# A change to a kernel

A Trainium2 kernel in raw Bass. Each change is traced through the code before it is run; then its result is given, and at the end why.

## The inputs

From the reference program:

~~~python
kernel_name = 'mk_prb_d2_jaxref_r8_40acb0'
~~~

The reference program's inputs, by name, type and shape:

~~~text
L0_attn_x: float32 [4, 512, 128]
L0_attn_W_disp: float32 [128, 256]
L0_attn_W_val: float32 [128, 128]
L0_attn_rel_pos_emb: float32 [64, 16]
L0_attn_W_strain: float32 [16, 16]
L0_attn_W_pos: float32 [16, 16]
L0_attn_W_bond: float32 [16, 1]
L0_attn_W_dmg: float32 [16, 16]
L0_attn_b_dmg: float32 [16]
L0_attn_W_dmg_out: float32 [16, 1]
L0_attn_b_dmg_out: float32 [1]
L0_attn_W_cproj: float32 [128, 128]
L0_ffn_scale: float32 [128]
L0_ffn_gate_w: float32 [16, 128]
L0_ffn_gate_b: float32 [16]
L0_ffn_mlp1_w: float32 [16, 256, 128]
L0_ffn_mlp1_b: float32 [16, 256]
L0_ffn_mlp2_w: float32 [16, 128, 128]
L0_ffn_mlp2_b: float32 [16, 128]
L1_attn_w_qkv: float32 [128, 384]
L1_attn_w_out: float32 [128, 128]
L1_ffn_rw1: float32 [128, 512]
L1_ffn_rb1: float32 [512]
L1_ffn_rw2: float32 [512, 8]
L1_ffn_rb2: float32 [8]
L1_ffn_W1: float32 [8, 128, 512]
L1_ffn_b1: float32 [8, 512]
L1_ffn_W2: float32 [8, 512, 128]
L1_ffn_b2: float32 [8, 128]
~~~

## The kernel

This version passes the check below. Parts that the changes do not touch are left out, as marked.

~~~python
from contextlib import ExitStack
import concourse.bass as bass
from concourse import mybir
F32 = mybir.dt.float32
F32R = mybir.dt.float32r
ALU = mybir.AluOpType
ACT = mybir.ActivationFunctionType
AX = mybir.AxisListType
P = 128
B, T, C = 4, 512, 128
NT = T // P
TT = B * NT
H0, BD, HS = 16, 16, 8
WIN = 64
G = 2
HG = H0 // G
PAD = WIN - 1
TP = PAD + T + 1
JQ = WIN // 4
E0, K0, I0 = 16, 4, 128
LIMIT, ALPHA = 7.0, 1.702
# ... lines 22 to 28 left out
RING = 4
# ... lines 30 to 34 left out
        self.sem, self.n = sem, 0
    def inc(self, instruction, by=1):
# ... lines 37 to 43 left out
def dram_rows(tensor, offset, dims):
    return bass.AP(tensor=tensor.tensor, offset=tensor.offset + offset, ap=dims)
def build(nc, t_in, out):
    ctx = ExitStack()
    with ctx:
        def sb(name, shape, dt=F32, where=ctx):
            return where.enter_context(nc.sbuf_tensor(name, shape, dt))
        def psum(name, shape, where=ctx):
            return where.enter_context(nc.psum_tensor(name, shape, F32))
        def sem(name):
            return ctx.enter_context(nc.semaphore(name))
# ... lines 55 to 72 stand in the diff
        last = v.max(m8[:, t, :], scores[:, t, :])
    link(last)
    full = [P, n, n_exp]
    kth = m8[:, :, k - 1:k].to_broadcast(full)
# ... lines 77 to 79 left out
    src, dst = eq, c0
    step = 1
    while step < n_exp:
        v.tensor_copy(dst[:, :, 0:step], src[:, :, 0:step])
        link(v.tensor_tensor(dst[:, :, step:], src[:, :, step:], src[:, :, :n_exp - step], ALU.add))
        src, dst = dst, (c1 if dst is c0 else c0)
# ... lines 86 to 90 left out
    link(v.tensor_tensor(gt[:], gt[:], dst[:], ALU.add))
    v.tensor_tensor(route[:], scores[:], m8[:, :, 0:1].to_broadcast(full), ALU.subtract).then_inc(exp_ready, 1)
    v.wait_ge(exp_done, 1)
    link(v.tensor_tensor(route[:], route[:], gt[:], ALU.mult))
# ... lines 95 to 103 stand in the diff
    w2T = sb("w2T", [P, E0, C], F32, l0)
    b1T = sb("b1T", [P, E0], F32, l0)
    wad = sb("wad", [P, G, 2, P], F32, l0)
    PT = sb("PT", [P, WIN], F32, l0)
# ... lines 108 to 110 left out
    bdo = sb("bdo", [P, 1], F32, l0)
    wval = sb("wval", [P, C], F32, l0)
    lones = sb("lones", [P, 4, 32], F32, l0)
    DHL = sb("DHL", [P, 2, B, TP], F32R, l0)
# ... lines 115 to 127 stand in the diff
        b1r = sb("b1r", [E0, 2 * I0], F32, su)
        wdisp = sb("wdisp", [P, G, P], F32, su)
        wdispT = sb("wdispT", [P, G, P], F32, su)
# ... lines 131 to 152 left out
        c1 = sb("c1", [P, TT, E0], F32, su)
        small = sb("small", [P, 2, TT], F32, su)
        S = [psum(f"su{i}", [P, 512], su) for i in range(8)]
        block = su.enter_context(nc.Block())
# ... lines 157 to 163 stand in the diff
        misc_pe, misc_sb, mlp_pe, mlp_sb = sem("misc_pe"), sem("misc_sb"), sem("mlp_pe"), sem("mlp_sb")
        mzt_pe, mzt_sb, gT_sb, sT_pe = sem("mzt_pe"), sem("mzt_sb"), sem("gT_sb"), sem("sT_pe")
        @block.sync
        def _(sp):
            for b in range(B):
                sp.dma_start(X[:, NT * b:NT * b + NT, :], x[:, NT * b:NT * b + NT, :]).then_inc(d_x[b], 16)
            wd = t_in["L0_attn_W_disp"]
            with nc.allow_non_contiguous_dma(reason="small weights"):
                sp.dma_start(wdisp[:], wd.rearrange("k (g n) -> k g n", g=G)).then_inc(d_attn_w, 16)
                for s, n in enumerate(("L0_attn_W_strain", "L0_attn_W_dmg")):
                    sp.dma_start(wrep[:, s, :], dram_rows(t_in[n], 0, [[0, HG], [BD, BD], [1, BD]])).then_inc(d_attn_w, 16)
                for s, n in enumerate(("L0_attn_W_bond", "L0_attn_W_dmg_out")):
                    sp.dma_start(wcol[:, s:s + 1], dram_rows(t_in[n], 0, [[0, HG], [1, BD], [1, 1]])).then_inc(d_attn_w, 16)
                sp.dma_start(bdmg[:], dram_rows(t_in["L0_attn_b_dmg"], 0, [[0, HG], [1, BD], [1, 1]])).then_inc(d_attn_w, 16)
                sp.dma_start(bdo[:], dram_rows(t_in["L0_attn_b_dmg_out"], 0, [[0, P], [1, 1]])).then_inc(d_attn_w, 16)
                sp.dma_start(rel[:], t_in["L0_attn_rel_pos_emb"]).then_inc(d_attn_w, 16)
                sp.dma_start(wpos[:], dram_rows(t_in["L0_attn_W_pos"], 0, [[BD, BD], [0, HG], [1, BD]])).then_inc(d_attn_w, 16)
                sp.dma_start(wval[:], t_in["L0_attn_W_val"]).then_inc(d_attn_w, 16)
                for half in range(2):
                    sp.dma_start(wcp[64 * half:64 * half + 64, :, :],
                                 t_in["L0_attn_W_cproj"].rearrange("(g r) n -> r g n", g=G)).then_inc(d_attn_w, 16)
                sp.dma_start(gw[:], t_in["L0_ffn_gate_w"]).then_inc(d_gate_w, 16)
                sp.dma_start(gb[:], dram_rows(t_in["L0_ffn_gate_b"], 0, [[0, P], [1, E0]])).then_inc(d_gate_w, 16)
                sp.dma_start(scl[:], dram_rows(t_in["L0_ffn_scale"], 0, [[1, P], [1, 1]])).then_inc(d_gate_w, 16)
# ... lines 188 to 199 stand in the diff
            link(pool.memset(ident[:], 0.0))
            pool.affine_select(out=ident[:], in_=ident[:], compare_op=ALU.not_equal, fill=1.0, base=0,
                               pattern=[[-1, P]], channel_multiplier=1).then_inc(const_ready, 1)
            pool.memset(nhalf[:], -0.5)
# ... lines 204 to 206 left out
            pool.affine_select(out=mask8[:], in_=mask8[:], compare_op=ALU.is_ge, fill=0.0, base=BD - 1,
                               pattern=[[BD, HG]], channel_multiplier=-1).then_inc(const_ready, 1)
# ... lines 209 to 214 left out
            pool.tensor_copy(mt2[:], mt[:].rearrange("t (q j) -> t q j", j=4).unsqueeze(2).to_broadcast([WIN, JQ, 32, 4])
                             ).then_inc(mt_ready, 1)
            pool.wait_ge(ss_ready, 1)
            link(pool.tensor_scalar(r2[:], ss[:], 1.0 / C, EPS, ALU.mult, ALU.add))
            pool.tensor_tensor(r2[:], r2[:], nhalf[:], ALU.pow).then_inc(r2_ready, 1)
            link(pool.memset(lones[:], 0.0))
            for hh in range(4):
                last = pool.memset(lones[:, hh, 8 * hh:8 * hh + 8], 1.0)
            link(last)
# ... lines 224 to 230 stand in the diff
            for b in range(B):
                v.wait_ge(d_x[b], 16)
                for t in range(NT * b, NT * b + NT):
                    last = v.bn_stats(stats[:, t, :], X[:, t, :])
# ... lines 235 to 277 left out
        def _(act):
# ... lines 279 to 294 left out
            for i in range(0, 4):
                act.wait_ge(mlp_pe, i + 1)
                dst, e = (w1T, 4 * i) if i < 4 else (w2T, 4 * i - 16)
                act.activation(dst[:, e:e + 4, :].rearrange("p e c -> p (e c)"), S[6 + i % 2][:, :], ACT.Copy,
                               scale=1.0 if i < 4 else (LIMIT + 1.0) / 2).then_inc(mlp_sb, 1)
            act.wait_ge(exp_ready, 1)
            act.activation(route[:], route[:], ACT.Exp).then_inc(exp_done, 1)
            for i in range(4, 8):
                act.wait_ge(mlp_pe, i + 1)
                dst, e = (w1T, 4 * i) if i < 4 else (w2T, 4 * i - 16)
                act.activation(dst[:, e:e + 4, :].rearrange("p e c -> p (e c)"), S[6 + i % 2][:, :], ACT.Copy,
                               scale=1.0 if i < 4 else (LIMIT + 1.0) / 2).then_inc(mlp_sb, 1)
# ... lines 307 to 310 left out
        def _(pe):
# ... lines 312 to 347 left out
            for i in range(8):
                if i == 2:
                    pe.wait_ge(gT_sb, 1)
                    pe.wait_ge(misc_sb, 2)
                    for n in range(NT):
                        last = pe.transpose(S[0][:, P * n:P * n + P], gscT[:, P * n:P * n + P], ident[:])
                    last.then_inc(sT_pe, 1)
# ... lines 355 to 361 stand in the diff
                src, e = (w1r, 4 * i) if i < 4 else (w2r, 4 * i - 16)
                for n in range(4):
                    last = pe.transpose(S[6 + i % 2][:, P * n:P * n + P], src[:, e + n, :], ident[:])
                last.then_inc(mlp_pe, 1)
            pe.wait_ge(mt_ready, 1)
            pe.wait_ge(mlp_sb, 8)
            for i in range(4):
                if i >= 2:
                    pe.wait_ge(mzt_sb, i - 1)
                for n in range(4):
                    last = pe.transpose(S[6 + i % 2][:, WIN * n:WIN * n + WIN],
                                        mt2[:, 4 * i + n, :, :].rearrange("t n j -> t (n j)"), ident[0:WIN, 0:WIN])
                last.then_inc(mzt_pe, 1)
    items_reduced, banks_free = sem("items_reduced"), sem("banks_free")
    strain_ready, gelu_done, th_ready = sem("strain_ready"), sem("gelu_done"), sem("th_ready")
# ... lines 377 to 393 stand in the diff
            PH = psum(f"PH{g}", [P, T], lp)
            PY = psum(f"PY{g}", [P, 4, C], lp)
            block = lp.enter_context(nc.Block())
            N0 = g * WIN
            Q0 = g * JQ
            U0 = g * 32
# ... lines 400 to 408 left out
            def _(pool):
                if g == 0:
                    pool.sem_inc(items_reduced, RING)
                    pool.sem_inc(banks_free, 2)
                    pool.sem_inc(y_used, 1)
                    pool.sem_inc(xg_ready, 1)
                def stage(it):
                    pool.tensor_copy(w1s[:], w1T[:, bass.ds(HG * g + it, 1), :]).then_inc(w1_staged, 1)
# ... lines 417 to 423 stand in the diff
                def item(n, j, t0):
                    slot = n % RING
                    v.wait_ge(items_reduced, N0 + j + 1)
                    for s, extra in ((0, PT[:, bass.ds(j, 1)]), (1, bdmg[:, 0:1])):
                        if s == 0 or n not in PE_ITEMS:
                            ins = v.scalar_tensor_tensor(out=ring[:, slot, s, :, t0:T], in0=AD[:, s, :, bass.ds(j + t0, T - t0)],
                                                         scalar=extra, in1=AD[:, s, :, PAD + t0:PAD + T],
                                                         op0=ALU.add, op1=ALU.subtract)
                    ins.then_inc(strain_ready, 1)
# ... lines 433 to 437 left out
                def glu_in(c, it, u):
                    v.wait_ge(h_ready, u + 1)
                    v.tensor_scalar(xg[:, c % 2, :], PH[:], b1T[:, bass.ds(HG * g + it, 1)], LIMIT,
# ... lines 441 to 447 stand in the diff
                    for i in range(4):
                        a = ACC[:, 4 * c + i, :]
                        ins = v.scalar_tensor_tensor(out=a, in0=PY[:, i, :], scalar=route[:, 4 * c + i, bass.ds(HG * g + it, 1)],
# ... lines 451 to 480 stand in the diff
                v.wait_ge(dh_ready, g + 1)
                v.tensor_tensor(DHL[:, 1], AD[:, 1], DHL[:, 0].bitcast(F32), ALU.subtract).then_inc(dl_ready, 1)
                item(1, 1, 32)
# ... lines 484 to 486 left out
            def _(act):
                def gelu(n, it, t0):
                    j, slot = 8 * it + n, n % RING
                    act.wait_ge(strain_ready, N0 + j + 1)
                    if n not in PE_ITEMS:
                        tiles = ring[:, slot, :, :, t0:T]
                        act.activation(tiles, tiles, ACT.Gelu).then_inc(gelu_done, 1)
                        return
                    f = 2 * (NPE * (D0 + it) + PE_ITEMS.index(n))
                    act.wait_ge(sd_ready, f + 1)
                    act.activation(ring[:, slot, 1, 0:2, t0:T], SD[:, :, t0:T], ACT.Gelu, bias=bdmg[:, 0:1]).then_inc(sd_taken, 1)
                    tiles = ring[:, slot, 0, :, t0:T]
                    act.activation(tiles, tiles, ACT.Gelu)
                    act.wait_ge(sd_ready, f + 2)
                    act.activation(ring[:, slot, 1, 2:4, t0:T], SD[:, :, t0:T], ACT.Gelu, bias=bdmg[:, 0:1]).then_inc(gelu_done, 1)
                def tanh(par, q, t0):
                    act.wait_ge(items_reduced, RING + N0 + 4 * q + 4)
                    act.activation(Z[:, bass.ds(q, 1), t0:T].rearrange("p o t -> p (o t)"), LG[:, par, 1, t0:T], ACT.Tanh,
# ... lines 505 to 525 stand in the diff
                act.copy(DHL[:, 0], AD[:, 1]).then_inc(dh_ready, 1)
                gelu(0, 0, 32)
                runs(act, body)
            @block.tensor
            def _(pe):
                def reduce(n, j, q, t0):
                    slot, par = n % RING, (n // 4) % 2
# ... lines 533 to 535 left out
                    for s in range(2):
                        for b in range(B):
                            mm = pe.matmul(LG[32 * b:32 * b + 32, par, s, t0:T], lred[:, s, n % 4, :], ring[:, slot, s, b, t0:T],
                                           start=(n % 4 == 0), stop=(n % 4 == 3))
                    mm.then_inc(items_reduced, 1)
                def strain(n, it, half, t0):
# ... lines 542 to 547 left out
                    for part in range(2):
                        for i in range(2):
                            mm = pe.matmul(SD[:, i, t0:T], eyes[:, 1, :], DHL[:, part, 2 * half + i, PAD + t0:PAD + T],
                                           start=False, stop=(part == 1))
                    mm.then_inc(sd_ready, 1)
                def hidden(c, u, staged):
                    pe.wait_ge(w1_staged, staged)
                    pe.wait_ge(xg_ready, u + 1)
                    pe.matmul(PH[:], w1s[:], tT[:, c, :], start=True, stop=True).then_inc(h_ready, 1)
                def expert_out(c, it, u):
                    pe.wait_ge(s_ready, u + 1)
                    pe.wait_ge(y_used, u + 1)
                    for i in range(4):
                        mm = pe.matmul(PY[:, i, :], xg[:, c % 2, P * i:P * i + P], w2T[:, bass.ds(HG * g + it, 1), :].rearrange("p o c -> p (o c)"),
# ... lines 562 to 568 stand in the diff
                    reduce(1, j + 1, 2 * it, t0)
# ... lines 570 to 639 stand in the diff
                        v.tensor_copy(wtT[:, 4 * i:4 * i + 4, :], W[i % 2][:]).then_inc(band_dve, 1)
# ... lines 641 to 668 stand in the diff
                    m = M0 + ti
                    act.wait_ge(vw_pe, m + 1)
                    act.wait_ge(vp_zero, g + 1)
                    act.wait_ge(nd_pe, m)
                    for hh in range(4):
                        ins = act.copy(vp[:, :, hh:HG:4, 8 * hh:8 * hh + 8],
                                       W[2][:].rearrange("p a c -> p (a c)").rearrange("p (n h e) -> p n h e", n=8, e=HS)[:, :, hh:HG:4, :])
                    ins.then_inc(vw_sb, 1)
# ... lines 677 to 715 stand in the diff
                        for n in range(4):
                            mm = pe.transpose(W[i % 2][:, n, :], wide[:, par, 4 * i + n, :], ident[:])
                        mm.then_inc(band_pe, 1)
                    pe.wait_ge(band_act, 4 * m + 4)
                    pe.wait_ge(band_dve, 4 * m + 4)
                    pe.wait_ge(vw_sb, m + 1)
                    pe.wait_ge(att_ready, m)
                    for bb in range(2):
                        for hh in range(4):
                            for t4 in range(4):
                                b, qd = 2 * bb + t4 // 2, t4 % 2
                                n = HG * b + 4 * qd + hh
                                pe.matmul(W[3][32 * t4:32 * t4 + 32, bb, :], lones[:, hh, :], wtT[:, n, :],
                                          start=(hh == 0), stop=(hh == 3))
                    for bb in range(2):
                        for k in range(2):
                            for hh in range(4):
                                for t4 in range(4):
                                    b, qd = 2 * bb + t4 // 2, t4 % 2
                                    n = HG * b + 4 * qd + hh
                                    mm = pe.matmul(W[3][32 * t4:32 * t4 + 32, 2 + bb, 64 * k:64 * k + 64],
# ... lines 737 to 754 stand in the diff
    b1c = sb("b1c", [P, E1, FQ], F32, l1)
    rb1c = sb("rb1c", [P, FQ], F32, l1)
    rw2 = sb("rw2", [P, FQ, 32], F32, l1)
    VA = sb("VA", [P, NT, H1, 32], F32, l1)
    NX = sb("NX", [P, NT, HQ, 4, 32], F32, l1)
# ... lines 760 to 765 left out
    neglo = sb("neglo", [P, 2], F32, l1)
    onesrow = sb("onesrow", [P, 1], F32, l1)
    zcol = sb("zcol", [P, 1], F32, l1)
# ... lines 769 to 780 stand in the diff
        HR = sb("HR", [P, FQ, B, T], F32, su)
        sc = sb("sc", [P, TT, E1], F32, su)
        m8 = sb("m81", [P, TT, 8], F32, su)
# ... lines 784 to 793 left out
        S = [psum(f"sv{i}", [P, 512], su) for i in range(8)]
# ... lines 795 to 801 left out
        rt_pe, rt_sb, cp_pe, sT_sb, sT_pe = (sem(n) for n in ("rt_pe", "rt_sb", "cp_pe", "sT_sb1", "sT_pe1"))
        gt_pe, gt_sb, b2_pe, b2_sb = sem("gt_pe"), sem("gt_sb"), sem("b2_pe1"), sem("b2_sb1")
# ... lines 804 to 809 stand in the diff
                sp.dma_start(rb1r[:], t_in["L1_ffn_rb1"].rearrange("(a p) -> a p", p=P)).then_inc(d_w[0], 16)
                sp.dma_start(rb2[:], dram_rows(t_in["L1_ffn_rb2"], 0, [[0, P], [1, E1]])).then_inc(d_w[0], 16)
                sp.dma_start(b1r[:], t_in["L1_ffn_b1"].rearrange("e (a p) -> (e a) p", p=P)).then_inc(d_w[0], 16)
                sp.dma_start(b2r1[:], t_in["L1_ffn_b2"]).then_inc(d_w[0], 16)
                sp.dma_start(W1f[:], t_in["L1_ffn_W1"].rearrange("e k f -> k e f")).then_inc(d_w[1], 16)
                sp.dma_start(W2[:], t_in["L1_ffn_W2"].rearrange("e (a p) c -> p e a c", p=P)).then_inc(d_w[1], 16)
                sp.wait_ge(w_zero, 1)
                sp.dma_start(rw2[:, :, 0:E1], t_in["L1_ffn_rw2"].rearrange("(a p) e -> p a e", p=P)).then_inc(d_w[2], 16)
# ... lines 818 to 823 left out
        def _(pool):
# ... lines 825 to 845 left out
            def rows(lo, hi, dst):
# ... lines 847 to 864 left out
        def _(v):
# ... lines 866 to 904 left out
        def _(act):
# ... lines 906 to 919 left out
            act.activation(gate[:], gate[:], ACT.Exp).then_inc(exp_done, 1)
        @block.tensor
        def _(pe):
            def turn(b):
                pe.wait_ge(xn_ready, b + 1)
                for i in range(NT):
                    last = pe.transpose(S[b][:, P * i:P * i + P], XN[:, NT * b + i, :], ident[:])
                last.then_inc(xT_pe, 1)
            for i in range(4):
                if i >= 2:
                    pe.wait_ge(rt_sb, i - 1)
# ... lines 931 to 936 stand in the diff
                for i in range(NT):
                    o = S[4 + b][:, P * i:P * i + P]
                    pe.matmul(o, routeT[:, NT * b + i, :], b2r[:], start=True, stop=False)
# ... lines 940 to 981 left out
    KS = sb("KS", [P, HQ, T], F32R, l1)
    QS = sb("QS", [P, HQ, T], F32R, l1)
    XB = sb("XB", [P, T], F32, l1)
    XP = sb("XP", [P, 2, T], F32R, l1)
    MX = sb("MX", [P, NT, HQ, 4], F32, l1)
    EX = sb("EX", [P, 2, 4, NT, T], F32, l1)
    hi = EX[:, 1, 0:2, 0:2, :]
    ND = sb("ND", [P, 2, T], F32, l1)
    AT = attT[:].rearrange("p g b t -> p (g b) t")
    HB = sb("HB", [P, 2, FQ, T], F32, l1)
# ... lines 992 to 994 left out
    PN = psum("PN", [P, T], l1)
# ... lines 996 to 1004 left out
    use = {name: n for n, name in enumerate(tasks)}
# ... lines 1006 to 1010 left out
    h_ready, h_relu, y_ready, y_used, d_done = (sem(n) for n in ("h_ready1", "h_relu", "y_ready1", "y_used1", "d_done"))
# ... lines 1012 to 1030 left out
    def _(sp):
# ... lines 1032 to 1036 left out
    def _(pool):
# ... lines 1038 to 1045 left out
    def _(pe):
# ... lines 1047 to 1049 left out
        def experts(b, first, end):
            for kind, e, n in pieces(first, end):
                if kind == "h":
                    pe.wait_ge(h_relu, UH * b + FQ * e + n + 1)
                    for k, (wp, xp) in enumerate(((0, 0), (0, 1), (1, 0))):
                        mm = pe.matmul(PHh[:, n % 2, :], W1[:, wp, e, P * n:P * n + P], XP[:, xp, :], start=(k == 0), stop=(k == 2))
# ... lines 1056 to 1060 left out
                for a in range(FQ):
                    mm = pe.matmul(PYy[:, n, :], HB[:, e % 2, a, P * n:P * n + P], W2[:, e, a, :],
# ... lines 1063 to 1065 left out
        def project(b, w, name):
            bank = fill(b, name)
            for n in range(2):
                mm = pe.matmul(bank[:, n, :], w[:, 2 * int(name[1]) + n].rearrange("p h s d -> p (h s d)"), XB[:], start=True, stop=True)
            mm.then_inc(filled, 1)
        def scores(b, p, kind, t):
            q = p // 2
            rows, cols = (QS, KS) if kind == "s" else (KS, QS)
            bank = fill(b, f"{kind}{p}.{t}")
            for n in range(2):
                r = 64 * (p % 2) + 32 * n
                mm = pe.matmul(bank[:, n, :], rows[r:r + 32, q, P * t:P * t + P], cols[r:r + 32, q, :], start=True, stop=True)
            mm.then_inc(filled, 1)
        def values(b, q, t):
            if t == 0:
                for i in range(NT - 2, NT):
                    pe.wait_ge(freed[slot_of(f"e{2 * q + 1}.{i}")], is_emptied(b, f"e{2 * q + 1}.{i}"))
                pe.wait_ge(nd_copied, HQ * b + q + 1)
            for hh in range(4):
                mm = pe.matmul(PN[32 * hh:32 * hh + 32, :], VA[:, t, 4 * q + hh, :], EX[:, q % 2, hh, t, :],
                               start=(t == 0), stop=(t == NT - 1))
            if t == NT - 1:
                mm.then_inc(nd_ready, 1)
# ... lines 1089 to 1278 left out
~~~

## The check

Each version is built for the chip and then run in the instruction-level simulator with its race detector on. The run must end, and the outputs must be finite and agree with the reference within bounds. A version can fail by a data race, a semaphore race, a deadlock, NaN or inf, wrong values, a read of memory that it has not written, or a refusal by the build. The simulator fills memory that was never written with NaN and refuses most reads of bytes that still belong to an earlier tile.

## Change 1, to the kernel above

~~~diff
--- before.py
+++ after.py
@@ -55,18 +55,16 @@
         ident = sb("ident", [P, P])
         ACC = sb("ACC", [P, TT, C])
         nhalf = sb("nhalf", [P, TT])
-        stats = sb("stats", [P, TT, 6])
         mv = sb("mv", [P, TT, 2])
         rstd = sb("rstd", [P, TT])
         attT = sb("attT", [P, G, 2, T])
         wcp = sb("wcp", [P, G, C])
         route = sb("route", [P, TT, E0])
-        b2r = sb("b2r", [E0, C])
-        carried = (attT, wcp, route, b2r)
+        carried = (attT, wcp, route)
         with ExitStack() as l0:
-            first_layer(nc, t_in, l0, sb, psum, sem, ident, ACC, nhalf, stats, mv, rstd, carried)
+            first_layer(nc, t_in, l0, sb, psum, sem, ident, ACC, nhalf, mv, rstd, carried)
         with ExitStack() as l1:
-            second_layer(nc, t_in, out, l1, sb, psum, sem, ident, ACC, nhalf, stats, mv, rstd, carried)
+            second_layer(nc, t_in, out, l1, sb, psum, sem, ident, ACC, nhalf, mv, rstd, carried)
 def top_k_route(v, link, scores, route, m8, gt, eq, c0, c1, small, n_exp, k, exp_ready, exp_done):
     n = scores.shape[1]
     for t in range(n):
@@ -95,9 +93,9 @@
     link(v.tensor_reduce(small[:, 0, :], route[:], AX.X, ALU.add))
     link(v.reciprocal(small[:, 1, :], small[:, 0, :]))
     return v.tensor_tensor(route[:], route[:], small[:, 1, :].unsqueeze(2).to_broadcast(full), ALU.mult)
-def first_layer(nc, t_in, l0, sb, psum, sem, ident, ACC, nhalf, stats, mv, rstd, carried):
+def first_layer(nc, t_in, l0, sb, psum, sem, ident, ACC, nhalf, mv, rstd, carried):
     x = t_in["L0_attn_x"].rearrange("b t c -> (b t) c").rearrange("(n p) c -> p n c", p=P)
-    attT, wcp, route, b2r = carried
+    attT, wcp, route = carried
     xnT = sb("xnT", [P, B, TP], F32, l0)
     tT = sb("tT", [P, B, T], F32, l0)
     w1T = sb("w1T", [P, E0, I0], F32, l0)
@@ -115,13 +113,16 @@
     eyes = sb("eyes", [P, 2, P], F32R, l0)
     AD = sb("AD", [P, 2, B, TP], F32, l0)
     Z = sb("Z", [P, JQ, T], F32, l0)
+    xg = sb("xg", [P, 2, T], F32, l0)
+    t2 = sb("t2", [P, T], F32, l0)
     d_x = [sem(f"d_x{b}") for b in range(B)]
     ad_pe, ad_sb, dh_ready, dl_ready = sem("ad_pe"), sem("ad_sb"), sem("dh_ready"), sem("dl_ready")
-    d_attn_w, d_gate_w, d_mlp_w, d_band0 = sem("d_attn_w"), sem("d_gate_w"), sem("d_mlp_w"), sem("d_band0")
-    band = nc.dram_tensor("band", [2, 2, 32, 64, P], F32, kind="Internal").ap()
+    d_attn_w, d_gate_w, d_mlp_w = sem("d_attn_w"), sem("d_gate_w"), sem("d_mlp_w")
+    band = nc.dram_tensor("band", [2, P, 32 * P], F32, kind="Internal").ap()
     with ExitStack() as su:
         X = sb("X", [P, TT, C], F32, su)
         XN = sb("XN", [P, TT, C], F32, su)
+        stats = sb("stats", [P, TT, 6], F32, su)
         TF = sb("TF", [P, TT, C], F32, su)
         w1r = sb("w1r", [P, E0, C], F32, su)
         w2r = sb("w2r", [P, E0, C], F32, su)
@@ -157,7 +158,7 @@
         s_pool, s_dve = Count(sem("su_pool")), Count(sem("su_dve"))
         mv_ready, rstd_ready, ss_ready, r2_ready = (sem(n) for n in ("mv_ready", "rstd_ready", "ss_ready", "r2_ready"))
         const_ready, xn_ready, tf_ready = sem("const_ready"), sem("xn_ready"), sem("tf_ready")
-        blk_ready, zero_ready, mt_ready = sem("blk_ready"), sem("zero_ready"), sem("mt_ready")
+        blk_ready, mt_ready = sem("blk_ready"), sem("mt_ready")
         xnT_pe, tT_pe, xnT_sb, tT_sb = sem("xnT_pe"), sem("tT_pe"), sem("xnT_sb"), sem("tT_sb")
         wt_pe, wt_sb, wad_pe, wad_sb = sem("wt_pe"), sem("wt_sb"), sem("wad_pe"), sem("wad_sb")
         gate_pe, exp_ready, exp_done = sem("gate_pe"), sem("exp_ready"), sem("exp_done")
@@ -188,12 +189,6 @@
                 sp.dma_start(b1r[:], t_in["L0_ffn_mlp1_b"]).then_inc(d_gate_w, 16)
                 sp.dma_start(w1r[:], dram_rows(t_in["L0_ffn_mlp1_w"], 0, [[2 * C, I0], [2 * I0 * C, E0], [1, C]])).then_inc(d_mlp_w, 16)
                 sp.dma_start(w2r[:], t_in["L0_ffn_mlp2_w"].rearrange("e h i -> h e i")).then_inc(d_mlp_w, 16)
-                sp.dma_start(b2r[:], t_in["L0_ffn_mlp2_b"]).then_inc(d_mlp_w, 16)
-            sp.wait_ge(zero_ready, 1)
-            flat = band.rearrange("a k n r s -> (a k n r s)").rearrange("(p f) -> p f", p=P)
-            for i in range(4):
-                sp.dma_start(flat[:, 2048 * i:2048 * i + 2048], Z[:, 0:4, :].rearrange("p q t -> p (q t)")).then_inc(d_band0, 16)
-            sp.wait_ge(d_band0, 64)
         @block.gpsimd
         def _(pool):
             link = chain_of(pool, s_pool)
@@ -224,7 +219,7 @@
             pool.memset(AD[:, :, :, 0:PAD], 0.0)
             pool.memset(AD[:, :, :, PAD + T:TP], 0.0)
             pool.memset(xnT[:, :, 0:PAD], 0.0)
-            pool.memset(xnT[:, :, PAD + T:TP], 0.0).then_inc(zero_ready, 1)
+            pool.memset(xnT[:, :, PAD + T:TP], 0.0)
         @block.vector
         def _(v):
             link = chain_of(v, s_dve)
@@ -355,7 +350,7 @@
                 if i >= 4:
                     pe.wait_ge(ad_sb, i - 3)
                 pe.matmul(S[2 + i % 4][:, :], wad[:, 0, i // 4, :], xnT[:, i % 4, PAD:PAD + T], start=True, stop=True).then_inc(ad_pe, 1)
-            pe.wait_ge(d_mlp_w, 48)
+            pe.wait_ge(d_mlp_w, 32)
             for i in range(8):
                 if i >= 2:
                     pe.wait_ge(mlp_sb, i - 1)
@@ -377,17 +372,16 @@
     w1_staged, h_ready, xg_ready, sig_ready, s_ready, y_ready, y_used = (
         sem(n) for n in ("w1_staged", "h_ready", "xg_ready", "sig_ready", "s_ready", "y_ready", "y_used"))
     sd_ready, sd_taken = sem("sd_ready"), sem("sd_taken")
-    zm_ready, zt_ready, mx_ready, zs_ready, ex_ready = (sem(n) for n in ("zm_ready", "zt_ready", "mx_ready", "zs_ready", "ex_ready"))
+    zm_ready, zt_ready, mx_half, mx_ready, zs_half, zs_ready, ex_ready = (
+        sem(n) for n in ("zm_ready", "zt_ready", "mx_half", "mx_ready", "zs_half", "zs_ready", "ex_ready"))
     d_out = [sem("d_skew0"), sem("d_skew1")]
     d_in = [sem("d_band_in0"), sem("d_band_in1")]
     band_pe, band_act, band_dve, vw_pe, vw_sb, nd_pe, rc_ready, att_ready = (
         sem(n) for n in ("band_pe", "band_act", "band_dve", "vw_pe", "vw_sb", "nd_pe", "rc_ready", "att_ready"))
-    vp_zero = sem("vp_zero")
+    vp_zero, pad_zero = sem("vp_zero"), sem("pad_zero")
     for g in range(G):
         with ExitStack() as lp:
             ring = sb(f"ring{g}", [P, RING, 2, B, T], F32, lp)
-            xg = sb(f"xg{g}", [P, 2, T], F32, lp)
-            t2 = sb(f"t2{g}", [P, 2, T], F32, lp)
             w1s = sb(f"w1s{g}", [P, I0], F32, lp)
             LG = psum(f"LG{g}", [P, 2, 2, T], lp)
             SD = psum(f"SD{g}", [P, 2, T], lp)
@@ -417,7 +411,7 @@
                 stage(0)
                 pool.memset(Z[:, 0:8, 0:32], 0.0)
                 with pool.Fori(0, 7) as it:
-                    pool.wait_ge(h_ready, U0 + 4 * it + 4)
+                    pool.wait_ge(h_ready, U0 + 2 * it + 2)
                     stage(it + 1)
             @block.vector
             def _(v):
@@ -441,7 +435,7 @@
                                     ALU.add, ALU.min).then_inc(xg_ready, 1)
                 def glu_out(c, u):
                     v.wait_ge(sig_ready, u + 1)
-                    v.scalar_tensor_tensor(out=xg[:, c % 2, :], in0=t2[:, c % 2, :], scalar=1.0, in1=xg[:, c % 2, :],
+                    v.scalar_tensor_tensor(out=xg[:, c % 2, :], in0=t2[:], scalar=1.0, in1=xg[:, c % 2, :],
                                            op0=ALU.add, op1=ALU.mult).then_inc(s_ready, 1)
                 def combine(c, it, u):
                     v.wait_ge(y_ready, u + 1)
@@ -451,30 +445,23 @@
                                                      in1=a, op0=ALU.mult, op1=ALU.add)
                     ins.then_inc(y_used, 1)
                 def body(it, t0, t0_next):
-                    j, u = 8 * it, U0 + 4 * it
+                    j, u = 8 * it, U0 + 2 * it
                     glu_in(0, it, u)
                     item(3, j + 3, t0)
                     item(4, j + 4, t0)
                     glu_out(0, u)
+                    item(5, j + 5, t0)
                     glu_in(1, it, u + 1)
-                    item(5, j + 5, t0)
+                    item(6, j + 6, t0)
                     combine(0, it, u)
+                    item(7, j + 7, t0)
                     glu_out(1, u + 1)
-                    glu_in(2, it, u + 2)
-                    item(6, j + 6, t0)
-                    item(7, j + 7, t0)
-                    combine(1, it, u + 1)
-                    glu_out(2, u + 2)
-                    glu_in(3, it, u + 3)
                     logits(0, 2 * it, t0)
                     if t0_next is not None:
                         item(0, j + 8, t0_next)
-                    combine(2, it, u + 2)
-                    glu_out(3, u + 3)
+                    combine(1, it, u + 1)
                     if t0_next is not None:
                         item(1, j + 9, t0_next)
-                    combine(3, it, u + 3)
-                    if t0_next is not None:
                         item(2, j + 10, t0_next)
                     logits(1, 2 * it + 1, t0)
                 item(0, 0, 32)
@@ -505,21 +492,19 @@
                                    bias=bdo[:, 0:1], scale=0.5).then_inc(th_ready, 1)
                 def sig(c, u):
                     act.wait_ge(xg_ready, u + 2)
-                    act.activation(t2[:, c % 2, :], xg[:, c % 2, :], ACT.Tanh, scale=ALPHA / 2).then_inc(sig_ready, 1)
+                    act.activation(t2[:], xg[:, c % 2, :], ACT.Tanh, scale=ALPHA / 2).then_inc(sig_ready, 1)
                 def body(it, t0, t0_next):
-                    u = U0 + 4 * it
+                    u = U0 + 2 * it
                     gelu(1, it, t0)
                     sig(0, u)
                     gelu(2, it, t0)
                     gelu(3, it, t0)
+                    gelu(4, it, t0)
                     sig(1, u + 1)
-                    gelu(4, it, t0)
                     tanh(0, 2 * it, t0)
                     gelu(5, it, t0)
-                    sig(2, u + 2)
                     gelu(6, it, t0)
                     gelu(7, it, t0)
-                    sig(3, u + 3)
                     if t0_next is not None:
                         gelu(0, it + 1, t0_next)
                     tanh(1, 2 * it + 1, t0)
@@ -562,7 +547,7 @@
                                        start=True, stop=True)
                     mm.then_inc(y_ready, 1)
                 def body(it, t0, t0_next):
-                    j, u, w = 8 * it, U0 + 4 * it, HG * g + it + 1
+                    j, u, w = 8 * it, U0 + 2 * it, HG * g + it + 1
                     strain(1, it, 1, t0)
                     reduce(0, j, 2 * it, t0)
                     hidden(1, u + 1, w)
@@ -570,70 +555,72 @@
                     strain(4, it, 0, t0)
                     expert_out(0, it, u)
                     reduce(2, j + 2, 2 * it, t0)
-                    hidden(2, u + 2, w)
                     strain(4, it, 1, t0)
                     reduce(3, j + 3, 2 * it, t0)
-                    expert_out(1, it, u + 1)
                     reduce(4, j + 4, 2 * it + 1, t0)
                     strain(6, it, 0, t0)
-                    hidden(3, u + 3, w)
                     strain(6, it, 1, t0)
+                    expert_out(1, it, u + 1)
                     reduce(5, j + 5, 2 * it + 1, t0)
                     reduce(6, j + 6, 2 * it + 1, t0)
                     if t0_next is not None:
                         strain(1, it + 1, 0, t0_next)
-                    expert_out(2, it, u + 2)
-                    if t0_next is not None:
-                        hidden(0, u + 4, w + 1)
+                        hidden(0, u + 2, w + 1)
                     reduce(7, j + 7, 2 * it + 1, t0)
-                    expert_out(3, it, u + 3)
                 hidden(0, U0, HG * g + 1)
                 pe.wait_ge(dl_ready, g + 1)
                 strain(1, 0, 0, 32)
                 runs(pe, body)
         with ExitStack() as sm:
             vp = sb(f"vp{g}", [P, 8, HG, 32], F32, sm)
-            zs = sb(f"zs{g}", [P, 2, 32, JQ, 4], F32, sm)
+            zs = sb(f"zs{g}", [P, 32, 2 * WIN], F32, sm)
             wide = sb(f"wide{g}", [P, 2, 32, P], F32, sm)
             wtT = sb(f"wtT{g}", [P, 32, P], F32, sm)
-            mx = sb(f"mx{g}", [P, 2, 32], F32, sm)
-            rc = sb(f"rc{g}", [P, 2, P], F32, sm)
-            ZT = psum(f"ZT{g}", [P, JQ, P], sm)
+            mx = sb(f"mx{g}", [P, 3, 32], F32, sm)
+            ZT = psum(f"ZT{g}", [P, JQ // 2, P], sm)
+            PH = psum(f"PHb{g}", [P, T], sm)
+            PY = psum(f"PYb{g}", [P, 4, C], sm)
             W = [psum(f"W{g}{i}", [P, 4, P], sm) for i in range(4)]
             block = sm.enter_context(nc.Block())
             M0 = NT * g
+            V0 = 32 * g + 16
+            def unit(i):
+                return V0 + i, HG * g + i // 2, 2 + i % 2
             @block.gpsimd
             def _(pool):
+                pool.memset(zs[:, :, WIN:], 0.0).then_inc(pad_zero, 1)
                 pool.memset(vp[:], 0.0).then_inc(vp_zero, 1)
             @block.sync
             def _(sp):
                 for ti in range(NT):
                     m, par = M0 + ti, ti % 2
+                    if ti == 0:
+                        sp.wait_ge(pad_zero, g + 1)
                     sp.wait_ge(ex_ready, m + 1)
                     if ti >= 2:
                         sp.wait_ge(d_in[par], 32 * (m // 2))
-                    for k in range(2):
-                        dst = dram_rows(band, (par * 2 + k) * 32 * 64 * P, [[P + 1, 64], [64 * P, 32], [1, WIN]])
-                        sp.dma_start(dst, zs[64 * k:64 * k + 64, par].rearrange("r n q j -> r n (q j)")).then_inc(d_out[par], 16)
-                    sp.wait_ge(d_out[par], 32 * (m // 2 + 1))
+                    sp.dma_start(band[par], zs[:].rearrange("r n s -> r (n s)")).then_inc(d_out[par], 16)
+                    sp.wait_ge(d_out[par], 16 * (m // 2 + 1))
                     if ti >= 2:
                         sp.wait_ge(band_pe, 8 * (m - 1))
                     for k in range(2):
-                        sp.dma_start(wide[64 * k:64 * k + 64, par], band[par, k].rearrange("n r s -> r n s")).then_inc(d_in[par], 16)
+                        rows = dram_rows(band, (par * 2 + k) * 64 * 32 * P, [[32 * P - 1, 64], [1, 32 * P]])
+                        sp.dma_start(wide[64 * k:64 * k + 64, par].rearrange("r n s -> r (n s)"), rows).then_inc(d_in[par], 16)
             @block.vector
             def _(v):
                 zh = Z[:, :, 0:WIN]
                 v.tensor_tensor(zh, zh, mz[:], ALU.add).then_inc(zm_ready, 1)
                 def weigh(ti):
-                    m, par = M0 + ti, ti % 2
-                    v.wait_ge(zt_ready, m + 1)
-                    zt = ZT[:].rearrange("p q (n j) -> p n q j", j=4)
-                    v.tensor_reduce(mx[:, par], zt, AX.XY, ALU.max).then_inc(mx_ready, 1)
+                    m = M0 + ti
+                    for h in range(2):
+                        v.wait_ge(zt_ready, 2 * m + h + 1)
+                        v.tensor_reduce(mx[:, 1 + h], ZT[:].rearrange("p q (n j) -> p n q j", j=4), AX.XY, ALU.max).then_inc(mx_half, 1)
+                    v.wait_ge(mx_half, 2 * m + 2)
+                    v.tensor_tensor(mx[:, 0], mx[:, 1], mx[:, 2], ALU.max).then_inc(mx_ready, 1)
                     v.wait_ge(mx_ready, m + 1)
-                    if ti >= 2:
-                        v.wait_ge(d_out[par], 32 * (m // 2))
-                    v.tensor_tensor(zs[:, par], zt, mx[:, par].unsqueeze(2).unsqueeze(3).to_broadcast([P, 32, JQ, 4]),
-                                    ALU.subtract).then_inc(zs_ready, 1)
+                    v.wait_ge(zs_half, 2 * m + 2)
+                    v.tensor_tensor(zs[:, :, 0:WIN], zs[:, :, 0:WIN], mx[:, 0].unsqueeze(2).to_broadcast([P, 32, WIN]), ALU.subtract
+                                    ).then_inc(zs_ready, 1)
                 def turn(ti):
                     for i in range(1, 8, 2):
                         v.wait_ge(band_pe, 8 * (M0 + ti) + i + 1)
@@ -641,28 +628,79 @@
                 def divide(ti):
                     m = M0 + ti
                     v.wait_ge(nd_pe, m + 1)
-                    v.reciprocal(rc[:], W[3][:, 0:2, :]).then_inc(rc_ready, 1)
+                    part = attT[:, g, :, P * ti:P * ti + P]
+                    v.reciprocal(part, W[3][:, 0:2, :]).then_inc(rc_ready, 1)
                     v.wait_ge(rc_ready, m + 1)
-                    v.tensor_tensor(attT[:, g, :, P * ti:P * ti + P], W[3][:, 2:4, :], rc[:], ALU.mult).then_inc(att_ready, 1)
+                    v.tensor_tensor(part, W[3][:, 2:4, :], part, ALU.mult).then_inc(att_ready, 1)
+                def glu_in(i):
+                    u, e, _ = unit(i)
+                    v.wait_ge(h_ready, u + 1)
+                    v.wait_ge(y_ready, u - 1)
+                    v.tensor_scalar(xg[:, i % 2, :], PH[:], b1T[:, e:e + 1], LIMIT, ALU.add, ALU.min).then_inc(xg_ready, 1)
+                def glu_out(i):
+                    u, _, _ = unit(i)
+                    v.wait_ge(sig_ready, u + 1)
+                    v.scalar_tensor_tensor(out=xg[:, i % 2, :], in0=t2[:], scalar=1.0, in1=xg[:, i % 2, :],
+                                           op0=ALU.add, op1=ALU.mult).then_inc(s_ready, 1)
+                def combine(i):
+                    u, e, c = unit(i)
+                    v.wait_ge(y_ready, u + 1)
+                    v.wait_ge(y_used, u - 1)
+                    for n in range(4):
+                        a = ACC[:, 4 * c + n, :]
+                        ins = v.scalar_tensor_tensor(out=a, in0=PY[:, n, :], scalar=route[:, 4 * c + n, e:e + 1],
+                                                     in1=a, op0=ALU.mult, op1=ALU.add)
+                    ins.then_inc(y_used, 1)
+                def onward(i):
+                    glu_out(i)
+                    if i < 15:
+                        glu_in(i + 1)
+                    if i >= 1:
+                        combine(i - 1)
                 weigh(0)
+                glu_in(0)
+                onward(0)
+                onward(1)
+                onward(2)
                 weigh(1)
+                onward(3)
+                onward(4)
+                onward(5)
+                onward(6)
+                turn(0)
                 weigh(2)
-                turn(0)
                 divide(0)
+                onward(7)
+                onward(8)
                 turn(1)
+                divide(1)
+                onward(9)
                 weigh(3)
-                divide(1)
-                for ti in range(2, NT):
-                    turn(ti)
-                    divide(ti)
+                onward(10)
+                onward(11)
+                turn(2)
+                divide(2)
+                onward(12)
+                onward(13)
+                onward(14)
+                onward(15)
+                combine(15)
+                turn(3)
+                divide(3)
             @block.scalar
             def _(act):
                 def weigh(ti):
-                    m, par = M0 + ti, ti % 2
+                    m = M0 + ti
+                    if ti >= 1:
+                        act.wait_ge(d_out[1 - ti % 2], 16 * ((m - 1) // 2 + 1))
+                    for h in range(2):
+                        act.wait_ge(zt_ready, 2 * m + h + 1)
+                        act.copy(zs[:, :, 32 * h:32 * h + 32].rearrange("p n (q j) -> p q n j", j=4),
+                                 ZT[:].rearrange("p q (n j) -> p q n j", j=4)).then_inc(zs_half, 1)
                     act.wait_ge(zs_ready, m + 1)
-                    act.activation(zs[:, par], zs[:, par], ACT.Exp).then_inc(ex_ready, 1)
-                def next_ad():
-                    for i in range(8):
+                    act.activation(zs[:, :, 0:WIN], zs[:, :, 0:WIN], ACT.Exp).then_inc(ex_ready, 1)
+                def next_ad(first, end):
+                    for i in range(first, end):
                         act.wait_ge(ad_pe, 8 + i + 1)
                         act.copy(AD[:, i // 4, i % 4, PAD:PAD + T], W[i % 2][:].rearrange("p n t -> p (n t)")).then_inc(ad_sb, 1)
                 def gather(ti):
@@ -677,39 +715,64 @@
                     for i in range(0, 8, 2):
                         act.wait_ge(band_pe, 8 * m + i + 1)
                         act.copy(wtT[:, 4 * i:4 * i + 4, :], W[i % 2][:]).then_inc(band_act, 1)
+                def sig(i):
+                    u, _, _ = unit(i)
+                    act.wait_ge(xg_ready, u + 2)
+                    act.activation(t2[:], xg[:, i % 2, :], ACT.Tanh, scale=ALPHA / 2).then_inc(sig_ready, 1)
                 weigh(0)
+                sig(0)
+                if g < G - 1:
+                    next_ad(0, 4)
+                sig(1)
+                if g < G - 1:
+                    next_ad(4, 8)
+                sig(2)
+                sig(3)
                 weigh(1)
-                if g < G - 1:
-                    next_ad()
+                sig(4)
+                sig(5)
+                sig(6)
+                sig(7)
+                gather(0)
                 weigh(2)
-                gather(0)
+                sig(8)
+                sig(9)
                 gather(1)
+                sig(10)
                 weigh(3)
+                sig(11)
+                sig(12)
                 gather(2)
+                sig(13)
+                sig(14)
+                sig(15)
                 gather(3)
             @block.tensor
             def _(pe):
                 def weigh(ti):
-                    m = M0 + ti
-                    pe.wait_ge(zs_ready, m)
-                    for q in range(JQ):
-                        mm = pe.transpose(ZT[:, q, :], Z[:, q, P * ti:P * ti + P], ident[:])
-                    mm.then_inc(zt_ready, 1)
-                def next_ad():
-                    for i in range(8):
+                    for h in range(2):
+                        done = 2 * (M0 + ti) + h
+                        pe.wait_ge(mx_half, done)
+                        pe.wait_ge(zs_half, done)
+                        for q in range(JQ // 2):
+                            mm = pe.transpose(ZT[:, q, :], Z[:, JQ // 2 * h + q, P * ti:P * ti + P], ident[:])
+                        mm.then_inc(zt_ready, 1)
+                def next_ad(first, end):
+                    for i in range(first, end):
                         if i >= 2:
                             pe.wait_ge(ad_sb, 8 + i - 1)
                         pe.matmul(W[i % 2][:].rearrange("p n t -> p (n t)"), wad[:, 1, i // 4, :], xnT[:, i % 4, PAD:PAD + T],
                                   start=True, stop=True).then_inc(ad_pe, 1)
-                    pe.wait_ge(ad_sb, 16)
-                def gather(ti):
-                    m, par = M0 + ti, ti % 2
+                def values(ti):
+                    m = M0 + ti
                     pe.wait_ge(vw_sb, m)
                     for n in range(8):
                         b, k = n // 2, 2 * ti + n % 2
                         mm = pe.matmul(W[2][:].rearrange("p a c -> p (a c)")[:, 64 * n:64 * n + 64], xnT[:, b, 64 * k:64 * k + P],
                                        wval[:, 64 * g:64 * g + 64], start=True, stop=True)
                     mm.then_inc(vw_pe, 1)
+                def gather(ti):
+                    m, par = M0 + ti, ti % 2
                     pe.wait_ge(d_in[par], 32 * (m // 2 + 1))
                     for i in range(8):
                         pe.wait_ge(band_dve if i % 2 else band_act, 4 * m + i // 2)
@@ -737,18 +800,59 @@
                                                    vp[:, 2 * b + k, 4 * qd + hh, :], wtT[:, n, 64 * k:64 * k + 64],
                                                    start=(hh == 0), stop=(hh == 3))
                     mm.then_inc(nd_pe, 1)
+                def hidden(i):
+                    u, e, c = unit(i)
+                    pe.wait_ge(xg_ready, u + 1)
+                    pe.matmul(PH[:], w1T[:, e, :], tT[:, c, :], start=True, stop=True).then_inc(h_ready, 1)
+                def expert_out(i):
+                    u, e, _ = unit(i)
+                    pe.wait_ge(s_ready, u + 1)
+                    pe.wait_ge(y_used, u + 1)
+                    for n in range(4):
+                        mm = pe.matmul(PY[:, n, :], xg[:, i % 2, P * n:P * n + P], w2T[:, e, :], start=True, stop=True)
+                    mm.then_inc(y_ready, 1)
+                def onward(i):
+                    if i < 15:
+                        hidden(i + 1)
+                    expert_out(i)
                 pe.wait_ge(zm_ready, g + 1)
                 weigh(0)
+                hidden(0)
+                if g < G - 1:
+                    next_ad(0, 4)
+                onward(0)
+                if g < G - 1:
+                    next_ad(4, 8)
+                    pe.wait_ge(ad_sb, 16)
+                onward(1)
+                onward(2)
                 weigh(1)
-                if g < G - 1:
-                    next_ad()
+                onward(3)
+                onward(4)
+                onward(5)
+                values(0)
+                onward(6)
+                gather(0)
                 weigh(2)
-                gather(0)
+                onward(7)
+                onward(8)
+                values(1)
+                gather(1)
+                onward(9)
                 weigh(3)
-                for ti in range(1, NT):
-                    gather(ti)
-def second_layer(nc, t_in, out, l1, sb, psum, sem, ident, ACC, nhalf, stats, mv, rstd, carried):
-    attT, wcp, route, b2r = carried
+                onward(10)
+                onward(11)
+                values(2)
+                gather(2)
+                onward(12)
+                onward(13)
+                onward(14)
+                onward(15)
+                values(3)
+                gather(3)
+def second_layer(nc, t_in, out, l1, sb, psum, sem, ident, ACC, nhalf, mv, rstd, carried):
+    attT, wcp, route = carried
+    b2r = sb("b2r", [E0, C], F32, l1)
     xT = sb("xT", [P, B, T], F32, l1)
     W1 = sb("W1", [P, 2, E1, FF], F32R, l1)
     W2 = sb("W2", [P, E1, FQ, C], F32, l1)
@@ -769,12 +873,14 @@
     sel = sb("sel", [P, P], F32, l1)
     outd = out.rearrange("b t c -> (b t) c").rearrange("(n p) c -> p n c", p=P)
     d_w = [sem(f"l1_w{i}") for i in range(3)]
+    d_b2 = sem("d_b2")
     ms_ready = sem("ms_ready")
     with ExitStack() as su:
         rw1 = sb("rw1", [P, FF], F32, su)
         W1f = sb("W1f", [P, E1, FF], F32, su)
         wqkv = sb("wqkv", [P, 3, C], F32, su)
         XN = sb("XN2", [P, TT, C], F32, su)
+        stats = sb("stats1", [P, TT, 6], F32, su)
         b1r = sb("b1r1", [E1 * FQ, P], F32, su)
         rb1r = sb("rb1r", [FQ, P], F32, su)
         rb2 = sb("rb2", [P, E1], F32, su)
@@ -804,6 +910,7 @@
         @block.sync
         def _(sp):
             with nc.allow_non_contiguous_dma(reason="small weights"):
+                sp.dma_start(b2r[:], t_in["L0_ffn_mlp2_b"]).then_inc(d_b2, 16)
                 sp.dma_start(wqkv[:], t_in["L1_attn_w_qkv"].rearrange("k (s n) -> k s n", s=3)).then_inc(d_w[0], 16)
                 sp.dma_start(wv[:], t_in["L1_attn_w_qkv"][:, 2 * C:3 * C]).then_inc(d_w[0], 16)
                 sp.dma_start(rw1[:], t_in["L1_ffn_rw1"]).then_inc(d_w[0], 16)
@@ -931,6 +1038,7 @@
                 for n in range(4):
                     last = pe.transpose(S[i % 2][0:E0, P * n:P * n + P], route[:, 4 * i + n, :], ident[:])
                 last.then_inc(rt_pe, 1)
+            pe.wait_ge(d_b2, 16)
             for b in range(B):
                 r = 64 * (b % 2)
                 pe.wait_ge(rt_sb, b + 1)
~~~

### Trace

1. Hunks in order.
- Root: `stats` and `b2r` leave the root scope; `carried` has three members.
- First layer: `xg` [P,2,T] and `t2` [P,T] become l0 tensors. `band` becomes [2,P,4096]. `d_band0` and `zero_ready` go, with the DRAM zero fill. `d_mlp_w` is awaited at 32.
- New semaphores: `mx_half`, `zs_half`, `pad_zero`, `d_b2`.
- lp block: two units per trip (`U0 + 2*it`), a single `t2`, reordered streams.
- sm block: `zs` [P,32,128], `mx` [P,3,32], no `rc`, `ZT` halved, new `PH`/`PY`. Units 16..31 of each g run here. `next_ad` is split, `values` is split from `gather`, and a skewed DRAM read replaces the skewed write.
- Second layer: `b2r` in l1 with its DMA, `stats1`, `pe.wait_ge(d_b2, 16)`.

2. Removed loads. `d_mlp_w` now gets w1r and w2r, 2*16 = 32, matching the wait. `b2r` is filled by one DMA on `d_b2`, and the routeT matmuls follow the wait for 16. The only printed waiter on `zero_ready` was the removed sync code.

3. Does the band still hold defined zeros? The pool writes `zs[:, :, WIN:]`, then `pad_zero`. Sync waits `pad_zero >= g+1` and `ex_ready >= m+1`, then writes all 128*4096 elements of `band[par]`. The read of local row r starts at 4096r - r. Element n*128+s is `zs[r,n,s-r]` for s >= r. For s < r it is column 128+s-r of block n-1, at least 65, which is pad. With n=0 it falls in row r-1, block 31, again pad. Local row 0 has no shift, so no access precedes its half. The largest end is 63*4095+4096, inside 64*4096. Repeated source bytes are only read. Closed: the layout equals the old skew.

4. DMA counts. m = 4g+ti. `d_out[par]` gains 16 per write, with wait 16*(m//2+1): g=0 gives 16,16,32,32; g=1 gives 48,48,64,64. `d_in` gains 32 per tile, and PE waits for the full total. `wide[par]` is rewritten after `band_pe >= 8*(m-1)`: for m=2 that is 8, gather 0 complete. Single `zs`: ACT waits `d_out[1 - ti % 2] >= 16*((m-1)//2+1)`, which is the write of m-1 complete, before its copies overwrite it.

5. Weigh chain. For h, PE waits `mx_half` and `zs_half` at 2m+h, so both readers of the previous half are done. DVE takes the max after `mx_half` 2m+2 and subtracts after `mx_ready` and `zs_half` 2m+2. ACT exponentiates after `zs_ready`. The next max is behind `mx_half` of the next tile's second half, which needs ACT's next copy, issued after its `zs_ready` wait. Slots of `mx` are safe. The copy's shapes are [P,8,32,4] on both sides, and column 32h+4q+j equals 4(8h+q)+j. The order is right.

6. Do ACT and DVE meet in one bank? Both wait `zt_ready >= 2*m+h+1` and both read all of `ZT`, two banks, with nothing ordering them. The PSUM page of the Trainium skill says ACT read against DVE read in one bank and quadrant raises a collision on the chip and mostly corrupts the reads. There is no write in the pair, so as a memory race the values do not depend on order. Whether the check counts read against read as a bank conflict is not settled by the printed lines. This stays open as the main risk.

7. PSUM space. sm: ZT 8*128*4 = 4096 B, 2 banks; PH 1, PY 1, W 4; total 8. lp: LG 4, SD 2, PH 1, PY 1; total 8.

8. SBUF in sm. Root: 512+8192+64+128+64+8192+1024+1024 = 19200. l0 printed: 9216+8192*3+64+2048+256+4+512+512+18432+1024+18432+32768+4096+2048 = 113988. Three lines are left out. The names `mz`, `lred` and `bdmg`, by their uses, would be 4096+1024+4. sm: 8192+16384+32768+16384+384 = 74112. The sum is 212424 B against about 212,800 B. It fits with about 400 B, subject to the omitted lines. The removal of `rc`, `stats` and `b2r` supplies that room. lp has 66048 in place of 74112, so it is smaller.

9. lp unit hazards. `t2` is single: sig(u+1) waits `xg_ready >= u+3`, set by glu_in(u+1), which DVE issues after glu_out(u). The skill describes the DVE queue as strict FIFO, so the read is finished. `xg` slot reuse: glu_in(u+2) follows combine(u), which waited for y_ready. `w1s`: the pool stages after h_ready U0+2it+2, both hidden matmuls done. At it=6 that is U0+14; after it=7 all 16 units are counted.

10. lp ordering. DVE item 5 needs reduce 1, item 6 reduce 2, item 7 reduce 3. PE reaches expert_out(0) after sig(0), and glu_out(0) precedes item 5. sig(1) follows gelu(4), whose second half needs strain(4,1), issued before reduce(3). strain(6,1) needs gelu(6)'s first take, which rests on item 6, gelu 5 and tanh(0), and tanh(0) needs reduce 3, already issued. expert_out(1) then has glu_out(1), behind item 7 and reduce 3. No cycle appears in the printed waits.

11. sm unit counts. V0 = 32g+16, following 16 lp units; the next U0 is 32. hidden(i) waits for glu_in(i-1), which guards PH. expert_out waits y_used u+1, combine(i-1) done. Is `v.wait_ge(y_used, u - 1)` too weak for ACC? It covers only units to u-3, but `y_ready >= u+1` already implies expert_out's own wait for y_used u+1. Closed by that line. The `y_ready >= u-1` wait releases the xg slot of unit u-2.

12. sm ordering. Start: hidden(1) needs glu_in(0); ACT does sig(0), four AD copies, sig(1), four more; PE supplies both quartets around onward(0). Middle: PE onward(6), gather(0), weigh(2); ACT sig(7), gather(0), weigh(2); DVE onward(6), turn(0), weigh(2), divide(0). sig(7) needs glu_in(7), inside onward(6). gather(0) needs att_ready 0. gather(1) needs att_ready 1, and divide(0) precedes turn(1). Last: onward(15) gives glu_out(15) and combine(14), then expert_out(15), combine(15), gather(3). No cycle.

13. Remaining operands. W[0]/W[1] pass from AD to transposes behind `ad_sb >= 16`. `values` waits `vw_sb >= m`; the vp copy waits nd_pe m and vp_zero. `divide` writes the reciprocal to attT, waits rc_ready, then multiplies; each DVE instruction has one PSUM tensor input. GpSimd touches only SBUF.

14. Weighing. The counts, layout and ordering close. The riskiest new access is the paired ACT copy and DVE reduce of `ZT`: the rewrite is closed by `pe.wait_ge(mx_half, done)` and `pe.wait_ge(zs_half, done)`, while the read pair is unordered but free of writes. Second is the space margin of about 400 B. The forecast is a pass, with a bank conflict as the leading alternative.

Verdict before the run: it passes the check (chance of passing: 70 in 100).

### Result

The version failed with a data race.

~~~text
PsumBankConflict: PSUM bank conflict (core 0): Activation READ(ZT0) and the earlier DVE READ(ZT0) both use PSUM bank 0, partitions 0-31, and nothing orders them: the earlier instruction is DVE instruction #372 and engine Activation is only synchronized with DVE instructions through #371.
Prior Instruction I-2417 : DVE TensorReduce wait:S[zt_ready]>=1 out=[dt.float32@mx0_set+32:[[96, 128], [1, 32]]] in=[dt.float32@ZT0_set:[[1024, 128], [4, 32], [128, 8], [1, 4]]] op=AluOpType.max axis=AxisListType.XY  update:S[mx_half]++1
Current Instruction I-2679 : ACT TensorCopy wait:S[zt_ready]>=1 out=[dt.float32@zs0_set:[[4096, 128], [4, 8], [128, 32], [1, 4]]] in=[dt.float32@ZT0_set:[[1024, 128], [1, 1024]]]  update:S[zs_half]++1
~~~

## Trying a fix

Step 6 found it: DVE #372, the `ZT0` reduce, and the ACT copy at m=0, h=0 share bank 0 behind `zt_ready>=1`; ACT is synchronized only through #371. Making ACT also wait for `mx_half` at 2m+h+1 orders the reads for both halves of every tile.

~~~diff
--- before.py
+++ after.py
@@ -696,4 +696,5 @@
                     for h in range(2):
                         act.wait_ge(zt_ready, 2 * m + h + 1)
+                        act.wait_ge(mx_half, 2 * m + h + 1)
                         act.copy(zs[:, :, 32 * h:32 * h + 32].rearrange("p n (q j) -> p q n j", j=4),
                                  ZT[:].rearrange("p q (n j) -> p q n j", j=4)).then_inc(zs_half, 1)
~~~

The reduce of half h raises `mx_half` to 2m+h+1, so the copy follows it, and PE still rewrites `ZT` only after both. The reduce waits for nothing from the copy of its own half, so no cycle appears; counts and space are unchanged. The remaining risk is a second fault in the interleaved expert units or the skewed band that this stop hid. A pass is likely. Chance of passing: 84 in 100.

The patched version passed the check.

The pass confirms that ordering the two reads of `ZT` suffices for the check; the patched version was not run on a chip. The patch cures the fault, giving up only the overlap of reduce and copy within a half. The older ACT wait on `zt_ready` is now implied by the one on `mx_half`. Making the reduce wait for `zs_half` at `2 * m + h + 1` instead would also order the pair.

## Why change 1 failed

The deciding rule, from the PSUM page of the Trainium skill, forbids two engines to use one bank and quadrant at once, reads against reads included. Before change 1 DVE alone read `ZT`; ACT's `weigh` touched only `zs`, after `zs_ready`. On a chip, overlapping reads would raise `PSUM_COLLISION` and mostly return wrong data; this kernel was not run there.

The trace in hindsight. The forecast of the trace was wrong. Step 6 found the exact pair, "with nothing ordering them", and cited the page, then left it open, noting "There is no write in the pair". It left unsettled whether the check counts two reads as a bank conflict, although the page it cited includes reads against reads.

Step 14 ranked the pair only as an alternative.

Step 8's total of 212424 B recounts correctly with the sizes that it infers for three left-out lines, and on them its claim about room holds: dropping `rc`, `stats` and `b2r` frees 1024+384+512 = 1920 B, more than the margin of about 400 B, so on that count the version would not fit without them. `xg`, `t2` and the larger `mx` add 4096+2048+128 = 6272 B while the sm block runs, a net growth of 4352 B. The patched version adds no tile, so these totals stand.

To carry over. When a change makes a second engine access a PSUM bank and quadrant that another engine uses, look for waits that order the two accesses, directly or through other engines; a shared wait on the producer alone leaves them free to conflict, even if both only read.
